# A change to a kernel

A Trainium2 kernel in raw Bass. Each change is traced through the code before it is run; then its result is given, and at the end why.

## The inputs

From the reference program:

~~~python
kernel_name = 'mk_gps_d1_gnn_r16_7db51c'
~~~

The reference program's inputs, by name, type and shape:

~~~text
x: float32 [6250, 256]
src: int32 [100000]
dst: int32 [100000]
edge_weight: float32 [100000]
L0_gnn_weight1: float32 [64, 256]
L0_gnn_weight2: float32 [64, 256]
L0_gnn_gamma: float32 [256]
L0_gnn_beta: float32 [256]
L0_mix_w_qkv: float32 [256, 768]
L0_mix_b_qkv: float32 [768]
L0_mix_kln_g: float32 [32]
L0_mix_kln_b: float32 [32]
L0_mix_vln_g: float32 [32]
L0_mix_vln_b: float32 [32]
L0_mix_w1: float32 [256, 256]
L0_mix_b1: float32 [256]
L0_mix_w2: float32 [256, 256]
L0_mix_b2: float32 [256]
L0_ffn_Wr: float32 [256, 8]
L0_ffn_br: float32 [8]
L0_ffn_ln_g: float32 [8, 256]
L0_ffn_ln_b: float32 [8, 256]
L0_ffn_W1: float32 [8, 256, 1024]
L0_ffn_b1: float32 [8, 1024]
L0_ffn_W2: float32 [8, 1024, 256]
L0_ffn_b2: float32 [8, 256]
~~~

## The kernel

This version passes the check below. Parts that the changes do not touch are left out, as marked.

~~~python
from contextlib import ExitStack
import concourse.bass as bass
from concourse import mybir
P = 128
ALU = mybir.AluOpType
ACT = mybir.ActivationFunctionType
F32 = mybir.dt.float32
F32R = mybir.dt.float32r
BF16 = mybir.dt.bfloat16
I32 = mybir.dt.int32
U32 = mybir.dt.uint32
AX = mybir.AxisListType
EPS = 1e-5
N_ACC = 4
QUAD = 4
MIX_FIRST = 10
MIX_KV = 1.8
MIX_DENSE = 1.05
EARLY = 12
S_QUADS = 3
SLOTS = 256
class Steps:
    def __init__(self, e, sem):
        self.e, self.sem, self.n = e, sem, 0
    def done(self, instruction):
        instruction.then_inc(self.sem, 1)
        self.n += 1
    def wait(self):
        self.e.wait_ge(self.sem, self.n)
def gps_layer(nc, x, src, dst, ew, w_gnn1, w_gnn2, w_qkv, row_bkv, kv_ln, w_mix1, w_mix2, cols_mix,
              row_b2, w_router, row_br, w_up, w_down, cols_expert, row_be, out):
    N, D = x.shape
    E = src.shape[0]
    NX, _, H = w_up.shape
    NT = -(-N // P)
    NP_ = NT * P
    TAIL = N - (NT - 1) * P
    ET = -(-E // P)
    EG = -(-ET // P)
    E_TAIL = E - (ET - 1) * P
    KC = D // P
    HC = H // P
    HD = D // 8
    CH = 512
    NCH = -(-NP_ // CH)
    TRASH = NP_
    ACC_ROWS = NP_ + P
    MT = (NP_ * 2 + NX * (SLOTS - 1)) // SLOTS
    LISTS = MT * SLOTS // P
    DX = D + 4
    CT = 7
    G = NT // CT
    NQ = -(-ET // QUAD)
    Q4 = D // 4
    assert ACC_ROWS * D // P // 512 % 5 == 0
# ... lines 56 to 63 stand in the diff
            return ctx.enter_context(nc.semaphore("s_" + name))
        def region(name, words, stack=ctx):
            t = stack.enter_context(nc.sbuf_tensor(name, [P, words], F32))
            at = [0]
            def carve(*shape, dtype=F32):
                n = 1
                for s in shape:
                    n *= s
                ap = t[:, at[0]:at[0] + n]
                at[0] += n
                assert at[0] <= words, (name, at[0], words)
                if dtype != F32:
                    ap = ap.bitcast(dtype)
                if len(shape) == 2:
                    ap = ap.rearrange("p (a b) -> p a b", a=shape[0])
                if len(shape) == 3:
                    ap = ap.rearrange("p (a b c) -> p a b c", a=shape[0], b=shape[1])
                return ap
            def again():
                at[0] = 0
            carve.again = again
            return carve
        bank = [ctx.enter_context(nc.psum_tensor(f"bank{i}", [P, 512], F32)) for i in range(8)]
        fixed = region("fixed", 4 * P + 512 + 8 * KC + 16 + 4 + 3 * P // 2)
        ident = fixed(P)
        before = fixed(P)
        after_ = fixed(P)
        zeros = fixed(512)
        cols = fixed(8, KC)
        iota8 = fixed(8)
        iota_p = fixed(P)
        missed = fixed(1)
        missed_i = fixed(1, dtype=I32)
        ident_b = fixed(P // 2).bitcast(BF16)
        ones_b = fixed(P // 2).bitcast(BF16)
        trash_col = fixed(1)
        eps_col = fixed(1)
        ones = ctx.enter_context(nc.sbuf_tensor("ones", [P, P], F32))
        node = region("node", NT * D)
        X = node(NT, D)
        turned = region("turned", NT * D)
        xnT = turned(KC, NP_)
        small = region("small", 10 * NT + LISTS + 2 * MT)
# ... lines 107 to 110 left out
        slot_i = small(LISTS, dtype=I32)
        tex = small(MT)
        tex_i = small(MT, dtype=I32)
        third = region("third", NT * D, late)
        work = region("work", 12992, late)
# ... lines 116 to 164 left out
        qT = work(KC, CH)
        ret = work(KC, CH)
        hT_mix = work(KC, CH)
# ... lines 168 to 171 left out
        s_ones, s_zeros, s_masks, s_identb = sem("ones"), sem("zeros"), sem("masks"), sem("identb")
# ... lines 173 to 175 left out
        vec = Steps(nc.vector, sem("vec"))
# ... lines 177 to 180 left out
        s_split, s_diag, s_diagp, s_base = sem("split"), sem("diag"), sem("diagp"), sem("base")
# ... lines 182 to 211 left out
        for q in range(NQ):
            due += MIX_DENSE if taken >= KV_STEPS else MIX_KV
            half, n = due / 2, 0
            while due > half and due >= 1:
# ... lines 216 to 225 left out
        def chunk(c):
            lo, hi = c * CH, min((c + 1) * CH, NP_)
# ... lines 228 to 247 left out
        def mix_tensor(e):
            yield
            def kv_add(t):
                rows = TAIL if t == NT - 1 else P
                e.wait_ge(s_kvln, 5 * t + 5)
                for g in range(2):
                    e.matmul(bank[6 + g][:, 0:P], kvn[0:rows, t % 2, g * P:(g + 1) * P],
                             kvn[0:rows, t % 2, D + g * P:D + (g + 1) * P], start=(t == 0), stop=False)
                    for i in range(2):
                        k = e.matmul(bank[6 + g][:, P + i:P + i + 1], kvn[0:rows, t % 2, i * D + g * P:i * D + (g + 1) * P],
                                     ones[0:rows, 0:1], start=False, stop=(t == NT - 1 and i == 1))
# ... lines 259 to 320 left out
        def tensor_edges(e):
            e.wait_ge(s_masks, 1)
            for t in range(NT):
# ... lines 324 to 326 left out
                for q in range(KC):
                    k = e.transpose(bank[4 + t % 4][:, q * P:(q + 1) * P], xn_ring[:, t // CT % 2, t % CT, q * P:(q + 1) * P], ident)
# ... lines 329 to 332 left out
            for use in range(6):
                rows = (src_f, raw_w, dst_f)[use // 2]
# ... lines 335 to 337 left out
                for g in range(g0, g1):
                    k = e.transpose(bank[use % 2][:, (g - g0) * P:(g - g0 + 1) * P], rows[:, g, :], ident)
# ... lines 340 to 387 left out
        def mix_vector(e):
            e.wait_ge(s_w, WEIGHTS)
            ring_waits(e)
            for row, row_b in ((bkv, bkv_b), (b2row, b2_b)):
# ... lines 392 to 395 left out
                vec.done(e.tensor_scalar(row_b, p1, ident[:, 0:1], None, ALU.mult))
# ... lines 397 to 400 left out
                vec.done(e.scalar_tensor_tensor(out=row_b, in0=p1, scalar=ident[:, 1:2], in1=row_b, op0=ALU.mult, op1=ALU.add))
                vec.done(e.tensor_tensor(r, r, p1, ALU.subtract))
                vec.wait()
                e.scalar_tensor_tensor(out=row_b, in0=r, scalar=ident[:, 2:3], in1=row_b, op0=ALU.mult, op1=ALU.add).then_inc(s_bias, 1)
                e.wait_ge(s_bias, 1 if row is bkv else 2)
# ... lines 406 to 408 left out
            for t in range(NT):
# ... lines 410 to 414 left out
                e.scalar_tensor_tensor(out=d3, in0=ksum.unsqueeze(2).broadcast_to((P, 16, HD)), scalar=-1.0 / HD, in1=g3,
                                       op0=ALU.mult, op1=ALU.add).then_inc(s_kvln, 1)
# ... lines 417 to 425 left out
                e.tensor_tensor(kvn[:, t % 2, :].rearrange("p (g d) -> p g d", d=HD), d3,
                                krs.unsqueeze(2).broadcast_to((P, 16, HD)), ALU.mult).then_inc(s_kvln, 1)
# ... lines 428 to 434 left out
            for i in range(2):
                vec.done(e.scalar_tensor_tensor(out=heads4(kvq[:, 0:P]), in0=four(kvln[:, i, 0, :]), scalar=1.0, in1=heads4(ident),
                                                op0=ALU.mult, op1=ALU.mult, accum_out=kcol[:, i:i + 1]))
                vec.wait()
            vec.done(e.memset(KV, 0.0))
            for g in range(2):
# ... lines 441 to 445 left out
                e.tensor_scalar(kvd[:, 0:P], ident, sums[:, 1:2], None, ALU.mult).then_inc(s_svd, 1)
                e.wait_ge(s_svp, g + 1)
                vec.done(e.tensor_tensor(heads4(R), heads4(bank[5][:, g * P:(g + 1) * P]), gv, ALU.mult))
                vec.wait()
                vec.done(e.scalar_tensor_tensor(out=heads4(R), in0=bv, scalar=float(N), in1=heads4(R), op0=ALU.mult, op1=ALU.add))
                vec.done(e.tensor_tensor(heads4(T), heads4(bank[6 + g][:, 0:P]), gv, ALU.mult))
                vec.wait()
                vec.done(e.scalar_tensor_tensor(out=heads4(T), in0=bv, scalar=sums[:, 0:1], in1=heads4(T), op0=ALU.mult, op1=ALU.add))
                vec.wait()
                vec.done(e.tensor_scalar(T, T, kcol[:, 0:1], None, ALU.mult))
                vec.wait()
                vec.done(e.scalar_tensor_tensor(out=T, in0=R, scalar=kcol[:, 1:2], in1=T, op0=ALU.mult, op1=ALU.add))
                vec.wait()
                for h in range(4):
                    r = slice(h * HD, (h + 1) * HD)
                    k = e.tensor_scalar(KV[r, g, r], T[r, r], 1.0 / N, None, ALU.mult)
# ... lines 462 to 487 left out
        def vector_edges(e):
            e.memset(ones[:, :], 1.0).then_inc(s_ones, 1)
            e.memset(zeros, 0.0).then_inc(s_zeros, 1)
            e.wait_ge(s_masks, 1)
            e.tensor_copy(ident_b, ident).then_inc(s_identb, 1)
# ... lines 493 to 500 left out
            for c in range(G):
# ... lines 502 to 517 left out
                for t in range(a, b):
                    e.tensor_scalar(xn_ring[:, c % 2, t - a, :], X[:, t, :], mv[:, t, 0:1], rstd[:, t:t + 1],
                                    ALU.subtract, ALU.mult).then_inc(s_xn, 1)
# ... lines 521 to 534 left out
            vec.done(e.tensor_scalar(least, least, float(NP_ - P), None, ALU.min))
            vec.wait()
            e.wait_ge(s_masks, 6)
            for h in range(2):
                e.tensor_scalar(diag[:, h, :], ident, least[:, h:h + 1], None, ALU.mult).then_inc(s_diag, 1)
# ... lines 540 to 549 left out
            e.tensor_scalar(trash_minus, src_c, -1.0, trash_col, ALU.mult, ALU.add)
# ... lines 551 to 556 left out
            vec.done(e.tensor_scalar(far, dst_rel, float(P), None, ALU.is_ge))
# ... lines 558 to 563 left out
            def select(q):
# ... lines 565 to 569 left out
                e.tensor_tensor(S[:, at:at + n, :], bank[q % 2][:, 0:n * P].rearrange("p (a b) -> p a b", a=n),
                                src_c[:, lo:lo + n].unsqueeze(2).broadcast_to((P, n, P)), ALU.is_equal).then_inc(s_select, 1)
                if q >= 2:
                    e.wait_ge(s_bt, q - 1)
                for t in tiles(q):
                    k = e.tensor_scalar(OH[:, t % (2 * QUAD), :], iota_p, dst_rel[:, t:t + 1], w_c[:, t:t + 1],
                                        ALU.is_equal, ALU.mult)
                k.then_inc(s_oh, 1)
                e.wait_ge(s_select, q + 1)
                for t in tiles(q):
                    k = e.scalar_tensor_tensor(
                        out=unread[:, t % QUAD, :], in0=S[:, t % (S_QUADS * QUAD), :], scalar=1.0, in1=after_,
                        op0=ALU.mult, op1=ALU.mult, accum_out=dup[:, t:t + 1])
                k.then_inc(s_dup, 1)
            def indices(q):
                lo, hi = tiles(q)[0], tiles(q)[-1] + 1
                e.wait_ge(s_dup, q + 1)
                vec.done(e.scalar_tensor_tensor(out=dup[:, lo:hi], in0=dup[:, lo:hi], scalar=1.0, in1=trash_minus[:, lo:hi],
                                                op0=ALU.min, op1=ALU.mult))
# ... lines 589 to 604 left out
            for i, a, b in NEGATED:
                k = e.tensor_scalar(ham_block(i, a, b), ham_block(i, a, b), -1.0, None, ALU.mult)
# ... lines 607 to 703 left out
        def iota_mask(e, ap, op, step):
            return e.affine_select(out=ap, in_=ones[:, :], compare_op=op, fill=0.0, base=0,
                                   pattern=[[step, P]], channel_multiplier=-step)
        def gpsimd_edges(e):
            e.wait_ge(s_ones, 1)
            iota_mask(e, ident, ALU.is_equal, -1).then_inc(s_masks, 1)
            iota_mask(e, before, ALU.is_gt, 1).then_inc(s_masks, 1)
            iota_mask(e, after_, ALU.is_gt, -1).then_inc(s_masks, 1)
            e.iota(trash_col, [[0, 1]], base=TRASH, channel_multiplier=1,
                   allow_small_or_imprecise_dtypes=True).then_inc(s_masks, 1)
            e.iota(iota8, [[1, 8]], base=0, channel_multiplier=0, allow_small_or_imprecise_dtypes=True).then_inc(s_masks, 1)
            e.iota(iota_p, [[1, P]], base=0, channel_multiplier=0, allow_small_or_imprecise_dtypes=True).then_inc(s_masks, 1)
# ... lines 716 to 719 left out
            for q in range(NQ):
                e.wait_ge(s_idx, q + 1)
                for t in tiles(q):
# ... lines 723 to 728 left out
                    e.indirect_dma_start(acc_dram[i], bass.IndirectOffsetOnAxis(put_i[:, t:t + 1], 0), M[:, t % (2 * QUAD), :],
                                         None, compute_op=ALU.add).then_inc(s_put[i], 16)
        def sync_edges(e):
# ... lines 732 to 737 left out
            PIECE = ACC_ROWS * D // P // 512 // 5
            def fill(n):
                i, j = n // 5, n % 5
                rows = acc_dram[i].rearrange("(p r) d -> p (r d)", p=P).rearrange("p (a b) -> p a b", b=512)
                e.dma_start(rows[:, j * PIECE:(j + 1) * PIECE, :],
                            zeros.unsqueeze(1).broadcast_to((P, PIECE, 512))).then_inc(s_acc0[i], 16)
# ... lines 744 to 752 left out
            def window(q):
# ... lines 754 to 756 left out
                e.dma_start(win[:, q % 3, :], xn_dram[bass.ds(row, P), :]).then_inc(s_win[q % 3], 16)
# ... lines 758 to 789 left out
        with nc.Block() as block:
# ... lines 791 to 811 left out
            def _(e):
                with if_missed(e):
                    e.tensor_scalar(far, dst_rel, float(P), None, ALU.is_ge).then_inc(second_table, 1)
# ... lines 815 to 818 left out
                    e.tensor_tensor(missing, w_c, far, ALU.mult).then_inc(second_table, 1)
# ... lines 820 to 827 left out
                    for t in range(ET):
# ... lines 829 to 831 left out
                        e.tensor_scalar(OH[:, t % 2, :], bank[t % 2][:, 0:P], src_c[:, t:t + 1], missing[:, t:t + 1],
                                        ALU.is_equal, ALU.mult).then_inc(second_select, 1)
# ... lines 834 to 843 left out
            def _(e):
                with if_missed(e):
                    def put_missed(t):
# ... lines 847 to 849 left out
                        e.indirect_dma_start(acc_dram[t % N_ACC], bass.IndirectOffsetOnAxis(put_i[:, t:t + 1], 0),
                                             M[:, QUAD + t % 2, :], None, compute_op=ALU.add).then_inc(added[t % N_ACC], 16)
                    e.wait_ge(second_table, 5)
                    for t in range(ET):
                        if t >= 3:
                            e.wait_ge(second_sum, t - 2)
                        e.indirect_dma_start(win[:, t % 3, :], None, xn_dram,
                                             bass.IndirectOffsetOnAxis(dst_ci[:, t:t + 1], 0)).then_inc(got[t % 3], 16)
# ... lines 858 to 867 left out
        xh2 = turned(2, CT, DX)
        W1 = turned(2, KC, H)
        W2 = turned(2, HC, D)
        work.again()
        xh = [xh2[:, 0], xh2[:, 1], work(CT, DX)]
        assert CT * DX <= KC * 5 * D
        work.again()
        work(tmp_at)
        accs = work(3, N_ACC, 2 * D)
        bst = work(KC, NCH, 6)
        bmv = work(KC, 2)
        bsc = work(KC)
        bbi = work(KC)
        work.again()
        work(tmp_at)
        Wr = work(KC, NX)
        brow = work(NX)
        L = work(NT, NX)
        zT = work(2, KC, P)
        top = work(NT, 8)
        topi = work(NT, 8, dtype=U32)
        oh1 = work(NT, NX)
        oh2 = work(NT, NX)
        ohs = work(NT, NX)
        place = work(NT, NX)
        cnt = work(NT, NX)
        prob = work(NT, 2)
        psum_ = work(NT)
        idf = work(NT, 2)
        posf = work(NT, 2)
        pos_i = work(NT, 2, dtype=I32)
        pos_b = work(NT, 2, dtype=I32)
        pos_hi = work(NT, 2)
        pos_lo = work(NT, 2)
        token = work(NT, dtype=I32)
        token_b = work(NT, dtype=I32)
        token_hi = work(NT)
        token_lo = work(NT)
        tot = work(NX)
        toti = work(NX, dtype=I32)
        endf = work(NX)
        base = work(NX)
        tile_start = work(MT)
        tcmp = work(MT, NX)
        hot_lo = work(4, 2 * P // 2).bitcast(BF16).rearrange("p s (i n) -> p s i n", i=2)
        hot = work(4, 2 * LISTS // 2).bitcast(BF16).rearrange("p s (i n) -> p s i n", i=2)
        hot_hi = work(4, 4 * LISTS // 2).bitcast(BF16).rearrange("p s (i v n) -> p s i v n", i=2, v=2)
# ... lines 915 to 920 stand in the diff
        s_tok, s_brz, s_rw, s_xtra = sem("tok"), sem("brz"), sem("rw"), sem("xtra")
        s_o2p, s_x2, s_ve2, s_root2 = sem("o2p"), sem("xsum"), sem("ve2"), sem("root2")
        s_z, s_zp, s_zT, s_lg = sem("z"), sem("zp"), sem("zT"), sem("lg")
        s_L, s_sm, s_idf, s_exp = sem("L"), sem("sm"), sem("idf"), sem("exp")
        s_wgt, s_xh = sem("wgt"), sem("xh")
        s_sumd = sem("sumd")
        s_xhd = [sem(f"xhd{i}") for i in range(3)]
        s_flat, s_rank, s_tst, s_tex = sem("flat"), sem("rank"), sem("tst"), sem("tex")
        s_hot, s_hota, s_list = sem("hot"), sem("hota"), sem("list")
        s_slot = sem("slot")
        pairs = -(-NT // 2)
        def in_pair(u):
            return range(2 * u, min(2 * u + 2, NT))
        products = [[u // 2 - 1] if u % 2 == 0 and u else [] for u in range(pairs)]
        measures = [[u // 2 - 1] if u % 2 and u > 1 else [] for u in range(pairs)]
        def group(g):
            return range(g * CT, (g + 1) * CT)
        roots = [(1, 0), (1, 1)]
        for g in range(G):
            roots += [(2, g)] + ([(1, g + 2)] if g + 2 < G else [])
        def nth_root(norm, g):
            return roots.index((norm, g)) + 1
        def landed_rows(e):
            for i in range(3):
                e.wait_ge(s_xhd[i], 16 * len(range(i, G, 3)))
        def tensor_nodes(e):
            def first_product(c):
                lo, hi, w = chunk(c)
                e.wait_ge(s_newT, min(4 * c + 4, NT))
                for m in range(KC):
                    if 2 * c + m >= 4:
                        e.wait_ge(s_o1, 2 * c + m - 3)
                    for q in range(KC):
                        k = e.matmul(bank[4 + (2 * c + m) % 4][:, 0:w], Hm[0][:, q, m * P:(m + 1) * P], newT[:, q, lo:hi],
                                     start=(q == 0), stop=(q == KC - 1))
                    k.then_inc(s_o1p, 1)
            e.wait_ge(s_ham, 1)
            for u in range(pairs):
                e.wait_ge(s_accs, 2 * u + 2)
                for t in in_pair(u):
                    if t >= 4:
                        e.wait_ge(s_newT, t - 3)
                    for q in range(KC):
                        at = (t % 2) * D + q * P
                        k = e.transpose(bank[t % 4][:, q * P:(q + 1) * P], accs[:, u % 3, 0, at:at + P], ident)
# ... lines 966 to 978 left out
            def turn(t):
# ... lines 980 to 982 left out
                for q in range(KC):
                    k = e.transpose(bank[(3, 6, 7)[t % 3]][:, q * P:(q + 1) * P], xh[t // CT % 3][:, t % CT, q * P:(q + 1) * P], ident)
# ... lines 985 to 1010 left out
            for t in range(NT):
# ... lines 1012 to 1014 left out
                for i in range(2):
                    k = e.matmul(bank[7][:, 0:2 * LISTS], hot_lo[:, s, i, :], hot_hi[:, s, i].rearrange("p v n -> p (v n)"),
                                 start=(t == 0 and i == 0), stop=(t == NT - 1 and i == 1))
                k.then_inc(s_list, 1)
        def vector_nodes(e):
            def measure(c):
                lo, hi = c * CH, min((c + 1) * CH, N)
# ... lines 1022 to 1045 left out
            vec.done(e.tensor_tensor(bsc, bsc, cols[:, 2, :], ALU.mult))
            vec.wait()
            vec.done(e.scalar_tensor_tensor(out=bbi, in0=bmv[:, :, 0], scalar=-1.0, in1=bsc, op0=ALU.mult, op1=ALU.mult))
# ... lines 1049 to 1054 left out
            vec.done(e.tensor_scalar(token_hi, token_b, float(-(TRASH // 64)), None, ALU.add))
# ... lines 1056 to 1072 left out
            def first_norm(g):
# ... lines 1074 to 1076 left out
                for t in group(g):
                    e.tensor_scalar(xh[g % 3][:, t - g * CT, 0:D], X[:, t, :], mv[:, t, 0:1], rstd[:, t:t + 1],
                                    ALU.subtract, ALU.mult).then_inc(s_z, 1)
            def second_norm(g):
                norm_inverse(2, g)
                e.wait_ge(s_zp, CT * (g + 1))
                for t in group(g):
                    k = e.tensor_scalar(xh[g % 3][:, t - g * CT, 0:D], xh[g % 3][:, t - g * CT, 0:D], mv[:, t, 0:1],
                                        rstd[:, t:t + 1], ALU.subtract, ALU.mult)
# ... lines 1086 to 1102 left out
            def weigh(g):
# ... lines 1104 to 1109 left out
                vec.done(e.tensor_tensor(prob[:, a:b], prob[:, a:b], psum_[:, a:b].unsqueeze(2).broadcast_to((P, CT, 2)),
                                              ALU.mult))
# ... lines 1112 to 1116 left out
                e.tensor_tensor(xh[g % 3][:, :, D:D + 2], prob[:, a:b], psum_[:, a:b].unsqueeze(2).broadcast_to((P, CT, 2)),
                                ALU.mult).then_inc(s_wgt, 1)
# ... lines 1119 to 1152 left out
            for i, oh in enumerate((oh1, oh2)):
                vec.done(e.tensor_tensor(oh, iota8.unsqueeze(1).broadcast_to((P, NT, NX)),
                                         idf[:, :, i:i + 1].broadcast_to((P, NT, NX)), ALU.is_equal))
# ... lines 1156 to 1161 left out
            for x_ in range(NX):
                vec.done(e.tensor_tensor_scan(place[:, :, x_], ones[:, 0:NT], cnt[:, :, x_], 0.0, ALU.mult, ALU.add))
            vec.wait()
            vec.done(e.tensor_scalar(toti, place[:, NT - 1, :], float(SLOTS - 1), None, ALU.add))
            vec.wait()
            vec.done(e.tensor_scalar(toti, toti, SLOTS.bit_length() - 1, None, ALU.logical_shift_right))
            vec.wait()
            vec.done(e.tensor_scalar(tot, toti, float(SLOTS), None, ALU.mult))
            vec.wait()
            vec.done(e.tensor_tensor_scan(endf, ones[:, 0:NX], tot, 0.0, ALU.mult, ALU.add))
            vec.wait()
            e.wait_ge(s_tst, 1)
            vec.done(e.tensor_tensor(tcmp, tile_start.unsqueeze(2).broadcast_to((P, MT, NX)),
                                     endf.unsqueeze(1).broadcast_to((P, MT, NX)), ALU.is_ge))
            vec.wait()
            vec.done(e.tensor_reduce(tex, tcmp, AX.X, ALU.add))
            vec.wait()
            vec.done(e.tensor_scalar(tex, tex, float(NX - 1), None, ALU.min))
            vec.wait()
            e.tensor_copy(tex_i, tex).then_inc(s_tex, 1)
            vec.done(e.tensor_tensor(base, endf, tot, ALU.subtract))
            vec.done(e.tensor_tensor(place, place, cnt, ALU.subtract))
            vec.wait()
            vec.done(e.tensor_tensor(place, place, bank[1][:, 0:NT * NX].rearrange("p (a b) -> p a b", b=NX), ALU.add))
            vec.wait()
            vec.done(e.tensor_tensor(place, place, base.unsqueeze(1).broadcast_to((P, NT, NX)), ALU.add))
            for i, oh in enumerate((oh1, oh2)):
                vec.wait()
                vec.done(e.tensor_tensor(ohs, oh, place, ALU.mult))
                vec.wait()
                vec.done(e.tensor_reduce(posf[:, :, i], ohs, AX.X, ALU.add))
            vec.wait()
            vec.done(e.tensor_copy(pos_i, posf))
            vec.wait()
            vec.done(e.tensor_scalar(pos_b, pos_i, 7, None, ALU.logical_shift_right))
            vec.wait()
            vec.done(e.tensor_copy(pos_hi, pos_b))
            vec.wait()
            vec.done(e.tensor_scalar(pos_b, pos_i, P - 1, None, ALU.bitwise_and))
            vec.wait()
            vec.done(e.tensor_copy(pos_lo, pos_b))
            vec.wait()
            for t in range(NT):
                s = t % 4
                if t >= 4:
                    e.wait_ge(s_list, t - 3)
                e.tensor_tensor(hot[:, s], iota_b[:, 0:LISTS].unsqueeze(1).broadcast_to((P, 2, LISTS)),
                                pos_hi[:, t, :].unsqueeze(2).broadcast_to((P, 2, LISTS)), ALU.is_equal).then_inc(s_hot, 1)
                e.tensor_tensor(hot_lo[:, s], iota_b.unsqueeze(1).broadcast_to((P, 2, P)),
                                pos_lo[:, t, :].unsqueeze(2).broadcast_to((P, 2, P)), ALU.is_equal).then_inc(s_hot, 1)
            e.wait_ge(s_list, NT)
            vec.done(e.tensor_scalar(slot_f, bank[7][:, 0:LISTS], 64.0, float(TRASH), ALU.mult, ALU.add))
# ... lines 1214 to 1220 stand in the diff
            def first_evict(c):
                lo, hi, w = chunk(c)
                for m in range(KC):
                    e.wait_ge(s_o1p, KC * c + m + 1)
                    e.activation(out1T[:, m, lo:hi], bank[4 + (2 * c + m) % 4][:, 0:w], ACT.Copy).then_inc(s_o1, 1)
            evicted = 0
            for u in range(pairs):
                for t in in_pair(u):
                    e.wait_ge(s_accp, t + 1)
                    e.activation(newT[:, :, t * P:(t + 1) * P], bank[t % 4][:, 0:2 * P].rearrange("p (k n) -> p k n", k=KC),
                                 ACT.Copy).then_inc(s_newT, 1)
                for c in products[u]:
                    first_evict(c)
                    evicted += 1
            for c in range(evicted, NCH):
# ... lines 1236 to 1243 stand in the diff
                for m in range(KC):
                    k = e.activation(out1T[:, m, lo:hi], out1T[:, m, lo:hi], ACT.Tanh, bias=bbi[:, m:m + 1], scale=bsc[:, m:m + 1])
                k.then_inc(s_tanh, 1)
            def norm_root(norm, g):
                a, b = g * CT, (g + 1) * CT
                e.wait_ge(s_ve2, nth_root(norm, g))
                e.activation(ve[:, a:b], ve[:, a:b], ACT.Sqrt).then_inc(s_root2, 1)
            norm_root(1, 0)
            norm_root(1, 1)
            for g in range(G):
                a, b = g * CT, (g + 1) * CT
                for t in group(g):
                    e.wait_ge(s_zp, t + 1)
                    if t >= 2:
                        e.wait_ge(s_lg, t - 1)
                    e.activation(zT[:, t % 2], bank[(3, 6, 7)[t % 3]][:, 0:2 * P].rearrange("p (k n) -> p k n", k=KC),
                                 ACT.Copy).then_inc(s_zT, 1)
                norm_root(2, g)
                if g + 2 < G:
                    norm_root(1, g + 2)
                e.wait_ge(s_sm, 2 * g + 2)
                e.activation(L[:, a:b], L[:, a:b], ACT.Exp)
                e.activation(prob[:, a:b], prob[:, a:b], ACT.Exp).then_inc(s_exp, 1)
            for t in range(NT):
                s = t % 4
                e.wait_ge(s_hot, 2 * t + 1)
                if t >= 4:
                    e.wait_ge(s_list, t - 3)
                for v, part in enumerate((token_hi, token_lo)):
                    k = e.activation(hot_hi[:, s, :, v, :], hot[:, s], ACT.Copy, scale=part[:, t:t + 1])
                k.then_inc(s_hota, 1)
        def gpsimd_nodes(e):
# ... lines 1276 to 1281 stand in the diff
            e.wait_ge(s_mh, KC * NCH)
            e.wait_ge(s_mfp, NT)
            e.wait_ge(s_mha, KC * NCH)
            e.wait_ge(s_ham, 1)
            for u in range(pairs):
                n = len(in_pair(u))
                if u >= 3:
                    e.wait_ge(s_accp, in_pair(u - 3)[-1] + 1)
                for i in range(N_ACC):
                    e.dma_start(accs[:, u % 3, i, 0:n * D].rearrange("p (t d) -> p t d", d=D),
                                acc_dram[i][2 * u * P:(2 * u + n) * P, :].rearrange("(t p) d -> p t d", p=P)).then_inc(s_accl[u % 3], 16)
            e.wait_ge(s_brz, 1)
            e.dma_start(brow[0:1, :], row_br.rearrange("(a n) -> a n", a=1)).then_inc(s_rw, 16)
            e.dma_start(Wr, w_router.rearrange("(k p) n -> p k n", p=P)).then_inc(s_rw, 16)
            def summed(g):
                e.wait_ge(s_x2, CT * (g + 1))
                e.dma_start(sum_dram[g * CT * P:(g + 1) * CT * P, :].rearrange("(t p) d -> p t d", p=P),
                            X[:, g * CT:(g + 1) * CT, :]).then_inc(s_sumd, 16)
            def normed(g):
                e.wait_ge(s_wgt, g + 1)
                e.wait_ge(s_xh, g + 1)
                e.wait_ge(s_idf, g + 1)
                e.dma_start(xh_dram[g * CT * P:(g + 1) * CT * P, :].rearrange("(t p) d -> p t d", p=P),
                            xh[g % 3]).then_inc(s_xhd[g % 3], 16)
            summed(0)
            summed(1)
            for g in range(G):
                if g + 2 < G:
                    summed(g + 2)
                if g:
                    normed(g - 1)
            normed(G - 1)
        tensor_nodes(nc.tensor)
        vector_nodes(nc.vector)
        scalar_nodes(nc.scalar)
        gpsimd_nodes(nc.gpsimd)
        sync_nodes(nc.sync)
        late.close()
        up = ctx.enter_context(nc.sbuf_tensor("up_parts", [P, 4 * KC * H + 2 * 2 * KC * SLOTS], F32R))
        down = ctx.enter_context(nc.sbuf_tensor("down_parts", [P, 4 * HC * D + 2 * HC * SLOTS], F32R))
        def parts(tensor, at, n, a, b):
            return tensor[:, at:at + n * a * b].rearrange("p (n a b) -> p n a b", n=n, a=a)
        W1s = parts(up, 0, 4, KC, H)
        xTs = parts(up, 4 * KC * H, 4, KC, SLOTS)
# ... lines 1326 to 1332 stand in the diff
        hf = node(2, 2 * SLOTS)
        yb = node(2, 2, D)
        wsel = node(2, 4)
# ... lines 1336 to 1368 stand in the diff
                    ps = bank[1 + (h // 2) % 4][:, (h % 2) * SLOTS:(h % 2 + 1) * SLOTS]
                    for q in range(KC):
                        for wp, xp in TERMS:
                            k = e.matmul(ps, W1s[:, 2 * b + wp, q, h * P:(h + 1) * P], xTs[:, 2 * b + xp, q, :],
                                         start=(q == 0 and (wp, xp) == TERMS[0]), stop=(q == KC - 1 and (wp, xp) == TERMS[-1]))
# ... lines 1374 to 1380 stand in the diff
                    if h % 2 == 0:
                        e.wait_ge(s_hl, 4 * i + h // 2 + 1)
                    for c in range(2):
                        for hp, wp in TERMS:
                            k = e.matmul(bank[5 + c][:, 0:D], hTs[:, hp, h, c * P:(c + 1) * P], W2s[:, 2 * b + wp, h, :],
                                         start=(h == 0 and hp == 0 and wp == 0), stop=(h == HC - 1 and hp == 1))
# ... lines 1387 to 1393 stand in the diff
                b = i % 2
                e.wait_ge(s_xf, i + 1)
                if i >= 2:
                    e.wait_ge(s_l1, HC * (i - 1))
                vec.done(e.tensor_copy(xTs[:, 2 * b], xf))
# ... lines 1399 to 1420 stand in the diff
                for j in range(4):
                    two = hTs[:, :, 2 * j:2 * j + 2, :].rearrange("p n a b -> p n (a b)")
                    e.wait_ge(s_hh, 4 * i + j + 1)
# ... lines 1424 to 1434 stand in the diff
                    e.wait_ge(s_ec[i % 3], 32 * (i // 3 + 1))
                    if i >= 2:
                        e.wait_ge(s_add, 16 * (2 * i - 4 + c + 1))
                    vec.done(e.tensor_tensor(yb[:, b, c, :], bank[5 + c][:, 0:D], erow[:, i % 3, :], ALU.add))
                    vec.wait()
                    e.wait_ge(s_ws, i + 1)
                    e.tensor_scalar(yb[:, b, c, :], yb[:, b, c, :], wsel[:, b, 2 * c:2 * c + 1], None, ALU.mult).then_inc(s_y, 1)
# ... lines 1442 to 1448 stand in the diff
                e.wait_ge(s_xeT, i + 1)
                e.wait_ge(s_ec[i % 3], 32 * (i // 3 + 1))
                if i:
                    e.wait_ge(s_xl, i)
                for q in range(KC):
                    k = e.activation(xf[:, q, :], bank[0][:, q * SLOTS:(q + 1) * SLOTS], ACT.Identity,
                                     bias=ecol[:, i % 3, KC + q:KC + q + 1], scale=ecol[:, i % 3, q:q + 1])
                k.then_inc(s_xf, 1)
            e.wait_ge(s_o2p, NT)
            high(0, W1, W1s, s_w1, s_w1h)
            rows_in(0)
            e.wait_ge(s_slot, 1)
            landed_rows(e)
            high(0, W2, W2s, s_w2, s_w2h)
            high(1, W1, W1s, s_w1, s_w1h)
            for i in range(MT):
                for j in range(4):
                    e.wait_ge(s_l1, HC * i + 2 * j + 2)
                    if 4 * i + j >= 2:
                        e.wait_ge(s_hl, 4 * i + j - 1)
                    for u in (2 * j, 2 * j + 1):
                        e.activation(hf[:, j % 2, (u % 2) * SLOTS:(u % 2 + 1) * SLOTS],
                                     bank[1 + j % 4][:, (u % 2) * SLOTS:(u % 2 + 1) * SLOTS], ACT.Gelu,
                                     bias=ecol[:, i % 3, 2 * KC + u:2 * KC + u + 1]).then_inc(s_g, 1)
                    e.wait_ge(s_g, HC * i + 2 * j + 2)
                    if i:
                        e.wait_ge(s_l2, i)
                    e.activation(hTs[:, 0, 2 * j:2 * j + 2, :].rearrange("p a b -> p (a b)"), hf[:, j % 2, :],
                                 ACT.Copy).then_inc(s_hh, 1)
                if i + 1 < MT:
                    rows_in(i + 1)
                    high(i + 1, W2, W2s, s_w2, s_w2h)
                if i + 2 < MT:
                    e.wait_ge(s_l1, HC * (i + 1))
# ... lines 1483 to 1517 stand in the diff
                e.dma_start(W1[:, b], w_up[bass.ds(x_, 1), :, :].rearrange("a (k p) n -> p (a k) n", p=P)).then_inc(s_w1[b], 16)
                e.dma_start(ecol[:, i % 3, :], cols_expert[bass.ds(x_, 1), :, :].rearrange("a p n -> (a p) n")).then_inc(s_ec[i % 3], 16)
                e.dma_start(erow[:, i % 3, :], row_be[bass.ds(x_, 1), :].broadcast_to((P, D))).then_inc(s_ec[i % 3], 16)
                e.dma_start(W2[:, b], w_down[bass.ds(x_, 1), :, :].rearrange("a (k p) n -> p (a k) n", p=P)).then_inc(s_w2[b], 16)
            e.wait_ge(s_tex, 1)
            e.wait_ge(s_sumd, 16 * G)
            e.wait_ge(s_z, NT)
            landed_rows(e)
            for i in range(MT):
                load(i)
            e.wait_ge(s_add, 16 * 2 * MT)
            copy_out(e, (0, 2))
            e.wait_ge(s_out, 16 * 4)
        def copy_out(e, pieces):
            step = N * D // 4
            for i in pieces:
                o_, s_ = (a.rearrange("n d -> (n d)")[i * step:(i + 1) * step].rearrange("(a b) -> a b", a=80) for a in (out, sum_dram))
                e.dma_start(o_, s_).then_inc(s_out, 16)
        tensor_experts(nc.tensor)
        vector_experts(nc.vector)
        scalar_experts(nc.scalar)
        gpsimd_experts(nc.gpsimd)
        sync_experts(nc.sync)
        nc.scalar.wait_ge(s_add, 16 * 2 * MT)
        copy_out(nc.scalar, (1, 3))
        nc.scalar.wait_ge(s_out, 16 * 4)
def kernel(x, src, dst, edge_weight, L0_gnn_weight1, L0_gnn_weight2, L0_gnn_gamma, L0_gnn_beta, L0_mix_w_qkv,
           L0_mix_b_qkv, L0_mix_kln_g, L0_mix_kln_b, L0_mix_vln_g, L0_mix_vln_b, L0_mix_w1, L0_mix_b1, L0_mix_w2,
           L0_mix_b2, L0_ffn_Wr, L0_ffn_br, L0_ffn_ln_g, L0_ffn_ln_b, L0_ffn_W1, L0_ffn_b1, L0_ffn_W2, L0_ffn_b2):
    import numpy as np
    import concourse.bacc as bacc
    from concourse.bass_utils import run_bass_kernel_spmd
    D, heads = 256, 8
    hd = D // heads
    def col(v):
        return np.asarray(v).reshape(-1, P).T
    bq3 = np.asarray(L0_mix_b_qkv).reshape(heads, 3, hd)
    NX = L0_ffn_W1.shape[0]
    arrays = {
        "x": x, "src": src, "dst": dst, "ew": edge_weight, "w_gnn1": L0_gnn_weight1, "w_gnn2": L0_gnn_weight2,
        "w_qkv": np.asarray(L0_mix_w_qkv).reshape(D, heads, 3, hd).transpose(0, 2, 1, 3).reshape(D, 3 * D),
# ... lines 1559 to 1569 left out
    args = [nc.dram_tensor(n, a.shape, mybir.dt.from_np(a.dtype), kind="ExternalInput").ap() for n, a in arrays.items()]
    out = nc.dram_tensor("out", tuple(x.shape), F32, kind="ExternalOutput").ap()
# ... lines 1572 to 1574 left out
~~~

## The check

Each version is built for the chip and then run in the instruction-level simulator with its race detector on. The run must end, and the outputs must be finite and agree with the reference within bounds. A version can fail by a data race, a semaphore race, a deadlock, NaN or inf, wrong values, a read of memory that it has not written, or a refusal by the build. The simulator fills memory that was never written with NaN and refuses most reads of bytes that still belong to an earlier tile.

## Change 1, to the kernel above

~~~diff
--- before.py
+++ after.py
@@ -56,8 +56,8 @@
     assert ET % 2 == 0 and NT % CT == 0 and D == 2 * P and TRASH % 64 == 0 and LISTS <= P
     xn_dram = nc.dram_tensor("xn_dram", (NP_, D), F32, kind="Internal").ap()
     acc_dram = [nc.dram_tensor(f"acc{i}_dram", (ACC_ROWS, D), F32, kind="Internal").ap() for i in range(N_ACC)]
-    xh_dram = nc.dram_tensor("xh_dram", (ACC_ROWS, DX), F32, kind="Internal").ap()
-    sum_dram = nc.dram_tensor("sum_dram", (ACC_ROWS, D), F32, kind="Internal").ap()
+    xh_dram = nc.dram_tensor("xh_dram", (TRASH + 2 * P, DX), F32, kind="Internal").ap()
+    sum_dram = nc.dram_tensor("sum_dram", (TRASH + 2 * P, D), F32, kind="Internal").ap()
     with ExitStack() as ctx:
         late = ctx.enter_context(ExitStack())
         def sem(name):
@@ -915,6 +915,7 @@
         iota_b = work(P // 2).bitcast(BF16)
         slot_f = work(LISTS)
         slot_t = work(LISTS)
+        slot_pad = work(LISTS // 2, 2)
         s_accl = [sem(f"accl{i}") for i in range(3)]
         s_accs, s_accp, s_newT, s_o1p, s_o1 = sem("accs"), sem("accp"), sem("newT"), sem("o1p"), sem("o1")
         s_bst, s_bnv, s_bnr, s_bn, s_tanh = sem("bst"), sem("bnv"), sem("bnr"), sem("bn"), sem("tanh")
@@ -1214,7 +1215,9 @@
             vec.wait()
             vec.done(e.tensor_tensor(slot_f, slot_f, bank[7][:, LISTS:2 * LISTS], ALU.add))
             vec.wait()
-            vec.done(e.tensor_scalar(slot_t, slot_f, float(TRASH), trash_col, ALU.is_equal, ALU.mult))
+            e.wait_ge(s_tst, 2)
+            vec.done(e.scalar_tensor_tensor(out=slot_t, in0=slot_f, scalar=float(TRASH), in1=slot_pad.rearrange("p a b -> p (a b)"),
+                                            op0=ALU.is_equal, op1=ALU.mult))
             vec.wait()
             e.tensor_tensor(slot_i, slot_f, slot_t, ALU.max).then_inc(s_slot, 1)
         def scalar_nodes(e):
@@ -1236,8 +1239,10 @@
                 first_evict(c)
             e.wait_ge(s_bnv, 1)
             e.activation(bsc, bsc, ACT.Sqrt).then_inc(s_bnr, 1)
-            e.dma_start(xh_dram[TRASH:TRASH + P, :], zeros[:, 0:DX]).then_inc(s_xtra, 16)
-            e.dma_start(sum_dram[TRASH:TRASH + P, :], zeros[:, 0:D]).then_inc(s_xtra, 16)
+            for half in range(2):
+                rows = slice(TRASH + half * P, TRASH + (half + 1) * P)
+                e.dma_start(xh_dram[rows, :], zeros[:, 0:DX]).then_inc(s_xtra, 16)
+                e.dma_start(sum_dram[rows, :], zeros[:, 0:D]).then_inc(s_xtra, 16)
             e.wait_ge(s_bn, 1)
             for c in range(NCH):
                 lo, hi, w = chunk(c)
@@ -1276,6 +1281,8 @@
             e.wait_ge(s_bn, 1)
             e.iota(token, [[P, NT]], base=0, channel_multiplier=1).then_inc(s_tok, 1)
             e.iota(tile_start, [[SLOTS, MT]], base=0, channel_multiplier=0,
+                   allow_small_or_imprecise_dtypes=True).then_inc(s_tst, 1)
+            e.iota(slot_pad, [[0, LISTS // 2], [P, 2]], base=TRASH, channel_multiplier=1,
                    allow_small_or_imprecise_dtypes=True).then_inc(s_tst, 1)
         def sync_nodes(e):
             e.wait_ge(s_mfin, NT)
@@ -1326,7 +1333,7 @@
         W2s = parts(down, 0, 4, HC, D)
         hTs = parts(down, 4 * HC * D, 2, HC, SLOTS)
         node.again()
-        xe = node(2, 2, DX)
+        xe = node(3, 2, DX)
         ecol = node(3, 2 * KC + HC)
         erow = node(3, D)
         xf = node(KC, SLOTS)
@@ -1336,33 +1343,34 @@
         s_w1 = [sem(f"w1{i}") for i in range(2)]
         s_w2 = [sem(f"w2{i}") for i in range(2)]
         s_ec = [sem(f"ec{i}") for i in range(3)]
-        s_xe = [sem(f"xe{i}") for i in range(2)]
+        s_xe = [sem(f"xe{i}") for i in range(3)]
         s_w1h, s_w2h, s_w1l, s_w2l = sem("w1h"), sem("w2h"), sem("w1l"), sem("w2l")
         s_xeT, s_xf, s_xl, s_wr, s_ws = sem("xeT"), sem("xf"), sem("xl"), sem("wr"), sem("ws")
         s_l1, s_g, s_hh, s_hl, s_l2 = sem("l1"), sem("g"), sem("hh"), sem("hl"), sem("l2")
         s_y, s_add, s_out = sem("y"), sem("add"), sem("out")
         TERMS = ((0, 0), (0, 1), (1, 0))
-        def flat_part(Ws, i, half, j=None):
+        WIDE = 1024
+        WIDES = KC * H // WIDE
+        def flat_part(Ws, i, half, j):
             w = Ws[:, 2 * (i % 2) + half].rearrange("p a b -> p (a b)")
-            return w if j is None else w[:, j * CH:(j + 1) * CH]
+            return w[:, j * WIDE:(j + 1) * WIDE]
         def flat_raw(W, i, j):
-            return W[:, i % 2].rearrange("p a b -> p (a b)")[:, j * CH:(j + 1) * CH]
+            return W[:, i % 2].rearrange("p a b -> p (a b)")[:, j * WIDE:(j + 1) * WIDE]
         def tensor_experts(e):
             def rows_in(i):
-                b = i % 2
-                e.wait_ge(s_xe[b], 32 * (i // 2 + 1))
+                e.wait_ge(s_xe[i % 3], 32 * (i // 3 + 1))
                 if i:
                     e.wait_ge(s_xf, i)
                 for q in range(KC):
                     for c in range(2):
-                        k = e.transpose(bank[0][:, q * SLOTS + c * P:q * SLOTS + (c + 1) * P], xe[:, b, c, q * P:(q + 1) * P], ident)
+                        k = e.transpose(bank[0][:, q * SLOTS + c * P:q * SLOTS + (c + 1) * P], xe[:, i % 3, c, q * P:(q + 1) * P], ident)
                 k.then_inc(s_xeT, 1)
             e.wait_ge(s_slot, 1)
             rows_in(0)
             for i in range(MT):
                 b = i % 2
                 e.wait_ge(s_xl, i + 1)
-                e.wait_ge(s_w1l, 4 * (i + 1))
+                e.wait_ge(s_w1l, WIDES * (i + 1))
                 for h in range(HC):
                     if i and h % 2 == 0:
                         e.wait_ge(s_g, HC * (i - 1) + h + 2)
@@ -1374,7 +1382,7 @@
                     k.then_inc(s_l1, 1)
                 if i + 1 < MT:
                     rows_in(i + 1)
-                e.wait_ge(s_w2l, 4 * (i + 1))
+                e.wait_ge(s_w2l, WIDES * (i + 1))
                 if i:
                     e.wait_ge(s_y, 2 * i)
                 for h in range(HC):
@@ -1387,7 +1395,7 @@
                 k.then_inc(s_l2, 1)
         def vector_experts(e):
             def low(i, W, Ws, high, done, j):
-                e.wait_ge(high, 4 * (i + 1))
+                e.wait_ge(high, WIDES * (i + 1))
                 e.tensor_tensor(flat_part(Ws, i, 1, j), flat_raw(W, i, j), flat_part(Ws, i, 0, j).bitcast(F32),
                                 ALU.subtract).then_inc(done, 1)
             def rows_in(i):
@@ -1399,22 +1407,22 @@
                 vec.wait()
                 e.tensor_tensor(xTs[:, 2 * b + 1], xf, xTs[:, 2 * b].bitcast(F32), ALU.subtract).then_inc(s_xl, 1)
                 ws = wsel[:, b, :].rearrange("p (c n) -> p c n", n=2)
-                e.wait_ge(s_xe[b], 32 * (i // 2 + 1))
+                e.wait_ge(s_xe[i % 3], 32 * (i // 3 + 1))
                 if i >= 2:
                     e.wait_ge(s_y, 2 * (i - 1))
-                e.tensor_scalar(ws, xe[:, b, :, D + 2:D + 4], tex[:, i:i + 1], None, ALU.is_equal).then_inc(s_wr, 1)
+                e.tensor_scalar(ws, xe[:, i % 3, :, D + 2:D + 4], tex[:, i:i + 1], None, ALU.is_equal).then_inc(s_wr, 1)
                 e.wait_ge(s_wr, 2 * i + 1)
-                e.tensor_tensor(ws, ws, xe[:, b, :, D:D + 2], ALU.mult).then_inc(s_wr, 1)
+                e.tensor_tensor(ws, ws, xe[:, i % 3, :, D:D + 2], ALU.mult).then_inc(s_wr, 1)
                 e.wait_ge(s_wr, 2 * i + 2)
                 e.tensor_tensor(wsel[:, b, 0:4:2], wsel[:, b, 0:4:2], wsel[:, b, 1:4:2], ALU.add).then_inc(s_ws, 1)
             e.wait_ge(s_o2p, NT)
             e.wait_ge(s_slot, 1)
             landed_rows(e)
             e.wait_ge(s_exp, G)
-            for j in range(4):
+            for j in range(WIDES):
                 low(0, W1, W1s, s_w1h, s_w1l, j)
             rows_in(0)
-            for j in range(4):
+            for j in range(WIDES):
                 low(0, W2, W2s, s_w2h, s_w2l, j)
             for i in range(MT):
                 b = i % 2
@@ -1424,11 +1432,11 @@
                     if i:
                         e.wait_ge(s_l2, i)
                     e.tensor_tensor(two[:, 1], hf[:, j % 2, :], two[:, 0].bitcast(F32), ALU.subtract).then_inc(s_hl, 1)
-                    if i + 1 < MT:
-                        low(i + 1, W1, W1s, s_w1h, s_w1l, j)
+                    if i + 1 < MT and j % 2:
+                        low(i + 1, W1, W1s, s_w1h, s_w1l, j // 2)
                 if i + 1 < MT:
                     rows_in(i + 1)
-                    for j in range(4):
+                    for j in range(WIDES):
                         low(i + 1, W2, W2s, s_w2h, s_w2l, j)
                 for c in range(2):
                     e.wait_ge(s_l2, i + 1)
@@ -1442,7 +1450,7 @@
         def scalar_experts(e):
             def high(i, W, Ws, loaded, done):
                 e.wait_ge(loaded[i % 2], 16 * (i // 2 + 1))
-                for j in range(4):
+                for j in range(WIDES):
                     k = e.activation(flat_part(Ws, i, 0, j), flat_raw(W, i, j), ACT.Copy)
                     k.then_inc(done, 1)
             def rows_in(i):
@@ -1483,35 +1491,35 @@
                     high(i + 2, W1, W1s, s_w1, s_w1h)
         def gpsimd_experts(e):
             def gather(i):
-                if i >= 2:
-                    e.wait_ge(s_xeT, i - 1)
-                    e.wait_ge(s_wr, 2 * (i - 1))
+                if i >= 3:
+                    e.wait_ge(s_xeT, i - 2)
+                    e.wait_ge(s_wr, 2 * (i - 2))
                 for c in range(2):
-                    e.indirect_dma_start(xe[:, i % 2, c, :], None, xh_dram,
-                                         bass.IndirectOffsetOnAxis(slot_i[:, 2 * i + c:2 * i + c + 1], 0)).then_inc(s_xe[i % 2], 16)
+                    e.indirect_dma_start(xe[:, i % 3, c, :], None, xh_dram,
+                                         bass.IndirectOffsetOnAxis(slot_i[:, 2 * i + c:2 * i + c + 1], 0)).then_inc(s_xe[i % 3], 16)
             e.wait_ge(s_slot, 1)
-            e.wait_ge(s_xtra, 32)
+            e.wait_ge(s_xtra, 64)
             landed_rows(e)
             e.wait_ge(s_sumd, 16 * G)
             e.wait_ge(s_z, NT)
-            gather(0)
-            gather(1)
+            for i in range(3):
+                gather(i)
             for i in range(MT):
-                if i + 2 < MT:
+                if 3 <= i + 2 < MT:
                     gather(i + 2)
                 for c in range(2):
                     n = 2 * i + c
                     e.wait_ge(s_y, n + 1)
-                    if n:
-                        e.wait_ge(s_add, 16 * n)
+                    if i and c == 0:
+                        e.wait_ge(s_add, 16 * 2 * i)
                     e.indirect_dma_start(sum_dram, bass.IndirectOffsetOnAxis(slot_i[:, n:n + 1], 0), yb[:, i % 2, c, :], None,
                                          compute_op=ALU.add).then_inc(s_add, 16)
         def sync_experts(e):
             def load(i):
                 b = i % 2
                 if i >= 2:
-                    e.wait_ge(s_w1l, 4 * (i - 1))
-                    e.wait_ge(s_w2l, 4 * (i - 1))
+                    e.wait_ge(s_w1l, WIDES * (i - 1))
+                    e.wait_ge(s_w2l, WIDES * (i - 1))
                 if i >= 3:
                     e.wait_ge(s_y, 2 * (i - 2))
                 x_ = e.value_load(tex_i[0:1, i:i + 1], min_val=0, max_val=NX - 1)
~~~

### Trace

1. Hunks in order.
 - `xh_dram` and `sum_dram` become TRASH+2P rows.
 - `slot_pad` is carved at the end of `work`.
 - `slot_t` is computed from `slot_pad` after `s_tst` >= 2.
 - Four zero fills raise `s_xtra` to 64.
 - A GpSimd iota writes `slot_pad`.
 - `xe` and `s_xe` go from two slots to three.
 - Weight splitting goes from four 512-column pieces to WIDES pieces of 1024.
 - The tensor, vector and scalar counts follow that split.
 - The gather runs three deep.
 - The scatter-add waits on `s_add` only when `i and c == 0`.
 - The load counts use WIDES.

2. Fill rows. TRASH = NP_, and the halves cover TRASH..TRASH+P-1 and TRASH+P..TRASH+2P-1, exactly the new extent. Four DMAs of 16 give 64, and the gather side waits `s_xtra` >= 64, the full total. Every pad row is therefore written before any gather or add.

3. Iota. The pattern `[[0, LISTS // 2], [P, 2]]`, base TRASH, gives TRASH+p in even columns and TRASH+P+p in odd ones. LISTS = 2*MT is even, so the carve has LISTS words. It is the second `s_tst` increment on GpSimd, behind `tile_start`, and the vector waits for 2 before reading it. The older wait for 1 still covers `tile_start`. All operands of the `scalar_tensor_tensor` are fp32 SBUF with LISTS elements. An unused slot has `slot_f` = TRASH, so `slot_i` becomes its pad row; a used one has product 0 and keeps its token through the max.

4. Does `slot_pad` land on live bytes, or overflow `work`? It follows `slot_t`, and GpSimd writes it after `s_bn`, like the neighbouring `token`. `accs` has been consumed to form the batch norm by then. The carve assert depends on `tmp_at` and NT, whose values are not printed. The growth is only LISTS <= 128 words of 12992, so no total can be formed.

5. Widths. Four values of `j` walk hidden blocks in pairs, so HC = 8 and H = 1024. KC*H = 2048 and HC*D = 2048, hence WIDES = 2 for both matrices. In the main loop, `j % 2` admits j = 1 and 3, giving pieces 0 and 1. For i = 0 the low W1 increments for tile 1 bring `s_w1l` to 4, and the tensor waits `WIDES * (i + 1)` = 4 at tile 1. Each `high` call gives 2 increments, and `low` waits `WIDES * (i + 1)`. For load(2) the waits are 2 and 2, the end of tile 0's low parts. These counts agree.

6. Gather ring. The prologue fills slots 0, 1 and 2. Iteration 0 has i+2 = 2 and skips. Iteration 1 runs gather(3) into slot 0 after `s_xeT` >= 1 and `s_wr` >= 2, the last readers of tile 0. A middle trip, gather(6), waits 4 and 8, covering tile 3. The last is gather(MT-1) at iteration MT-3. Each `s_xe[k]` is waited at 32 per use, the full value of both gathers. Vector rows_in(3) runs at vector iteration 2, and gather(3) needs only `s_y` values up to tile 0, so no cycle appears. Slot 2 lies over old `X` bytes, and `s_sumd` at 16*G with `s_z` at NT precede all gathers.

7. Node space: with D = 256, `xe` is 3*2*260 = 1560 words, 520 more than before. The printed carves sum to roughly 1560+36+768+512+1024+1024+16 = 4940 words. The region has NT*256, with NT a multiple of 7 whose value is not printed; any NT of 21 or more holds this.

8. Do the two adds of one tile hit the same `sum_dram` row? The Trainium skill's DMA page warns that accumulates in flight on the same bytes lose updates. A 256-slot tile belongs to one expert, and a token's two choices are different experts, so real rows are distinct across c = 0 and 1. Pad rows differ by P between the two columns and by partition inside one. Across tiles, `e.wait_ge(s_add, 16 * 2 * i)` is met only when all 2*i issued adds have finished. The DRAM side is disjoint or ordered.

9. The removed wait was `if n: e.wait_ge(s_add, 16 * n)`, which kept one add in flight at a time. What else relied on that? The vector still has, for i >= 2, `e.wait_ge(s_add, 16 * (2 * i - 4 + c + 1))` before it rewrites `yb[:, b, c, :]`. For i = 2, c = 0 this is `s_add` >= 16, meant to say that add 0, which reads `yb[:, 0, 0]`, has finished. Adds 0 and 1 are now both issued at GpSimd iteration 0, with only `s_y` >= 2 between them. Both increment `s_add` by one on each of 16 engines. A value of 16 can be, for example, 10 from add 0 and 6 from add 1, with six engines still reading `yb[:, 0, 0]`. The Trainium skill's DMA page describes exactly this: two DMAs in flight sharing one semaphore let a wait pass before the earlier has landed, and completion is not ordered across engines.

10. Does another chain close it? Before this store, vector iteration 2 waits for `s_l2`, `s_hh`, `s_ec` and, in rows_in(3), `s_xe[0]`. The last proves that gather(3) completed. Gather(3) is issued at GpSimd iteration 1 before the `s_add` >= 32 wait there, so it proves only that adds 0 and 1 were issued. `s_y` comes from the vector itself, and the waits printed in `tensor_experts` and `scalar_experts` do not touch `s_add`. Nothing orders add 0's completion before the write.

11. Middle trip: i = 5, c = 0 waits 16*7 = 112, while adds 6 and 7 are both in flight above 96, so the fault is the same. For c = 1 the target is 128, the full sum of both, which is sound. The last tile repeats the c = 0 case. The final `s_add` waits use the full total 16*2*MT and hold.

12. Weighing. Row padding, widths, ring depth and fills all close. The remaining fault is the odd-multiple `s_add` wait at vector tile 2, c = 0, which increments of either in-flight add can meet. It is a semaphore race first, with the `yb` overwrite as its consequence. Numbers would probably still be right on a friendly schedule, so a pass remains possible if completions are treated as strictly ordered on the one GpSimd queue. The forecast is that the semaphore race is reported.

Verdict before the run: it fails with a semaphore race (chance of passing: 24 in 100).

### Result

The version failed with a semaphore race.

~~~text
SemaphoreRace: DVE (I-49475) waits for semaphore $254 s_add >= 1712, which can be met by Pool (I-52651) (incremented it to 1712) and also by Pool (I-52651) (incremented it to 1712), Pool (I-52655) (incremented it to 1728), Pool (I-52664) (incremented it to 1760): on hardware the wait may pass after either.
~~~

## Trying a fix

Step 9 found it: 1712 = 16 * 107 is the vector wait at i = 55, c = 0. I-52651 is add 106 and I-52655 (1728) add 107, in flight together; 1760 belongs to add 109. The wait must demand both adds of tile i - 2.

~~~diff
--- before.py
+++ after.py
@@ -1443,5 +1443,5 @@
                     e.wait_ge(s_ec[i % 3], 32 * (i // 3 + 1))
                     if i >= 2:
-                        e.wait_ge(s_add, 16 * (2 * i - 4 + c + 1))
+                        e.wait_ge(s_add, 16 * 2 * (i - 1))
                     vec.done(e.tensor_tensor(yb[:, b, c, :], bank[5 + c][:, 0:D], erow[:, i % 3, :], ALU.add))
                     vec.wait()
~~~

At i = 55 the wait becomes 1728, the full total of adds 0 to 107. Adds 108 and 109 follow GpSimd's own wait for 1728, so their increments come after all those counted. Both adds of tile i - 2 need only earlier `s_y` values, so no cycle arises. No space or other count changes. The remaining risk is a hidden conflict between the paired adds in `sum_dram`, whose rows look disjoint. Chance of passing: 88 in 100.

The patched version passed the check.

The run confirms that the vector wait was the only thing this check still refused; the patched version was not run on a chip. The patch cures the fault. The store at c = 0 now also waits for the second add of tile i - 2. At c = 1 the value is unchanged. The three-deep gather and the paired adds stay, and no other printed `s_add` wait asks for one of two adds in flight.

## Why change 1 failed

The DMA page of the Trainium skill decides it: with two DMAs in flight on one semaphore, a count short of the total of both does not by itself say that either has landed. Before the change, `if n: e.wait_ge(s_add, 16 * n)` let no add start until the previous one had finished, and so protected the vector line. By that page a chip could overwrite `yb` before the add reads it, a harm not run.

The trace in hindsight. The forecast was right. Step 9 has the deciding rule, and step 11's remark on the last tile names the place.
Step 7 is false in one number: its "+16" for `wsel` should be 8, as `node(2, 4)` shows, so the sum is 4932, not 4940; the conclusion stands.
Step 12 places the fault "at vector tile 2, c = 0"; the message names i = 55. The asserts on NT, `ACC_ROWS` and `LISTS` give NT = 49 and, with NX = 8, MT = 56, so 55 is the last tile. There no `rows_in(i + 1)` follows.
Steps 10 and 11 are too strong for earlier tiles. The vector there has waited for gather(i + 1), issued after the adds of tile i - 2. Within one ring a later packet's write comes after an earlier packet's read, and an engine's semaphore increment lands after its earlier writes. Likely the checker orders the earlier tiles in this way.
The message's 1760 entry, the second add of tile 54, stays unexplained: that add follows the Pool's wait for both adds of tile 53.
Step 4 rested on the left-out `tmp_at`; the patched version, which keeps `slot_pad`, settles it.

To carry over. When a change lets two DMAs that share a semaphore be in flight together, recheck every wait on that semaphore, on every engine. When DMAs share a semaphore and a `wait_ge` on it is not already met by increments that the waiting engine knows to have landed, an increment that the wait does not count, and that the waiting engine does not already know to have landed, must be ordered after that wait or after the increments that it counts, as adds 108 and 109 are for the patched wait; otherwise the wait must count it too, or the DMA needs a semaphore of its own.
